# A change to a kernel

A Trainium2 kernel in Tile. Each change is traced through the code before it is run; then its result is given, and at the end why.

## The reference

~~~python
import numpy as np
import jax
import jax.numpy as jnp
def _softmax(x, axis=-1):
    return jax.nn.softmax(x, axis=axis)
def _gelu(x):
    return jax.nn.gelu(x, approximate=True)
def _silu(x):
    return jax.nn.silu(x)
def _sigmoid(x):
    return jax.nn.sigmoid(x)
def _layernorm(x, axis=-1, eps=1e-05):
    m = jnp.mean(x, axis=axis, keepdims=True)
    v = jnp.var(x, axis=axis, keepdims=True)
    return (x - m) / jnp.sqrt(v + eps)
def _scatter_add(tgt, idx, src, axis=0):
    return tgt.at[idx].add(src)
def _segment_sum(src, seg, n):
    return jax.ops.segment_sum(src, seg, n)
kernel_name = 'mk_gnn_preln_d1_gnn_r8_733625'
def setup_inputs(seed: int=0):
    np.random.seed(seed)
    _w = jnp.asarray
    def _rec_inputs():
        import jax
        import jax.numpy as jnp
        _gk = jax.random.key(seed)
        x = -0.0005963 + 1.001 * jax.random.normal(jax.random.fold_in(_gk, 1), (384, 1024), jnp.float32)
        _s = jax.random.randint(jax.random.fold_in(_gk, 2), (3072,), 0, 384, jnp.int32)
        _d = jax.random.randint(jax.random.fold_in(_gk, 3), (3072,), 0, 384, jnp.int32)
        _loop = jnp.arange(384, dtype=jnp.int32)
        src = jnp.concatenate([_s, _d, _loop])
        dst = jnp.concatenate([_d, _s, _loop])
        _o = jnp.argsort(dst, stable=True)
        src = src[_o]
        dst = dst[_o]
        edge_type_5 = jax.random.randint(jax.random.fold_in(_gk, 12), (6528,), 0, 5, jnp.int32)
        return (x, src, dst, edge_type_5)
    x, src, dst, edge_type_5 = _rec_inputs()
    def _L0_gnn_setup():
        import jax, jax.numpy as jnp
        import numpy as np
        N = 384
        E = 12288
        IN_F = 1024
        OUT_F = 1024
        H = 16
        D = OUT_F // H
        NUM_ETYPES = 4
        def _build_mask(edge_index, edge_type, edge_type_weights, dtype):
            src, dst = (edge_index[0], edge_index[1])
            w = jax.nn.softplus(edge_type_weights)
            mask = jnp.full((N, N), -jnp.inf, dtype=dtype)
            mask = mask.at[src, dst].set(w[edge_type - 1])
            diag = jnp.diagonal(mask)
            idx = jnp.arange(N)
            mask = mask.at[idx, idx].set(jnp.where(jnp.isneginf(diag), w[3], diag))
            return mask
        key = jax.random.key(seed)
        ks = jax.random.split(key, 20)
        p = lambda k, shape: jax.random.normal(k, shape, dtype=jnp.float32) * 0.02
        return {'x': jax.random.normal(ks[0], (N, IN_F), dtype=jnp.float32), 'edge_index': jax.random.randint(ks[1], (2, E), 0, N), 'edge_type': jax.random.randint(ks[2], (E,), 1, NUM_ETYPES + 1), 'edge_type_weights': jnp.ones((NUM_ETYPES,), jnp.float32) + 0.1 * jax.random.normal(ks[3], (NUM_ETYPES,), dtype=jnp.float32), 'wq': p(ks[4], (OUT_F, IN_F)), 'bq': p(ks[5], (OUT_F,)), 'wk': p(ks[6], (OUT_F, IN_F)), 'bk': p(ks[7], (OUT_F,)), 'wv': p(ks[8], (OUT_F, IN_F)), 'bv': p(ks[9], (OUT_F,)), 'wiq': p(ks[10], (OUT_F, OUT_F)), 'biq': p(ks[11], (OUT_F,)), 'wik': p(ks[12], (OUT_F, OUT_F)), 'bik': p(ks[13], (OUT_F,)), 'wiv': p(ks[14], (OUT_F, OUT_F)), 'biv': p(ks[15], (OUT_F,)), 'wo': p(ks[16], (OUT_F, OUT_F)), 'bo': p(ks[17], (OUT_F,))}
    _L0_gnn_all = _L0_gnn_setup()
    _L0_gnn_in = {k: v for k, v in _L0_gnn_all.items() if k in ('edge_type_weights', 'wq', 'bq', 'wk', 'bk', 'wv', 'bv', 'wiq', 'biq', 'wik', 'bik', 'wiv', 'biv', 'wo', 'bo')}
    del _L0_gnn_all
    return {'x': x, 'src': src, 'dst': dst, 'edge_type_5': edge_type_5, 'L0_gnn_edge_type_weights': _L0_gnn_in['edge_type_weights'], 'L0_gnn_wq': _L0_gnn_in['wq'], 'L0_gnn_bq': _L0_gnn_in['bq'], 'L0_gnn_wk': _L0_gnn_in['wk'], 'L0_gnn_bk': _L0_gnn_in['bk'], 'L0_gnn_wv': _L0_gnn_in['wv'], 'L0_gnn_bv': _L0_gnn_in['bv'], 'L0_gnn_wiq': _L0_gnn_in['wiq'], 'L0_gnn_biq': _L0_gnn_in['biq'], 'L0_gnn_wik': _L0_gnn_in['wik'], 'L0_gnn_bik': _L0_gnn_in['bik'], 'L0_gnn_wiv': _L0_gnn_in['wiv'], 'L0_gnn_biv': _L0_gnn_in['biv'], 'L0_gnn_wo': _L0_gnn_in['wo'], 'L0_gnn_bo': _L0_gnn_in['bo']}
def reference(x, src, dst, edge_type_5, L0_gnn_edge_type_weights, L0_gnn_wq, L0_gnn_bq, L0_gnn_wk, L0_gnn_bk, L0_gnn_wv, L0_gnn_bv, L0_gnn_wiq, L0_gnn_biq, L0_gnn_wik, L0_gnn_bik, L0_gnn_wiv, L0_gnn_biv, L0_gnn_wo, L0_gnn_bo):
    import jax
    import jax.numpy as jnp
    def _L0_gnn_ref(x, edge_index, edge_type, edge_type_weights, wq, bq, wk, bk, wv, bv, wiq, biq, wik, bik, wiv, biv, wo, bo):
        import jax, jax.numpy as jnp
        import numpy as np
        N = 384
        E = 12288
        IN_F = 1024
        OUT_F = 1024
        H = 16
        D = OUT_F // H
        NUM_ETYPES = 4
        def _build_mask(edge_index, edge_type, edge_type_weights, dtype):
            src, dst = (edge_index[0], edge_index[1])
            w = jax.nn.softplus(edge_type_weights)
            mask = jnp.full((N, N), -jnp.inf, dtype=dtype)
            mask = mask.at[src, dst].set(w[edge_type - 1])
            diag = jnp.diagonal(mask)
            idx = jnp.arange(N)
            mask = mask.at[idx, idx].set(jnp.where(jnp.isneginf(diag), w[3], diag))
            return mask
        q = x @ wq.T + bq
        k = x @ wk.T + bk
        v = x @ wv.T + bv
        q2 = (q @ wiq.T + biq).reshape(N, H, D).transpose(1, 0, 2)
        k2 = (k @ wik.T + bik).reshape(N, H, D).transpose(1, 0, 2)
        v2 = (v @ wiv.T + biv).reshape(N, H, D).transpose(1, 0, 2)
        mask = _build_mask(edge_index, edge_type, edge_type_weights, x.dtype)
        scale = 1.0 / np.sqrt(D).astype(np.float32)
        scores = jnp.einsum('hnd,hmd->hnm', q2, k2) * scale + mask[None]
        attn = jax.nn.softmax(scores, axis=-1)
        out = jnp.einsum('hnm,hmd->hnd', attn, v2)
        out = out.transpose(1, 0, 2).reshape(N, OUT_F)
        return out @ wo.T + bo
    edge_index = jnp.stack([src, dst])
    h = jnp.maximum(_layernorm(x, axis=-1), 0.0)
    x = x + _L0_gnn_ref(h, edge_index, edge_type_5, L0_gnn_edge_type_weights, L0_gnn_wq, L0_gnn_bq, L0_gnn_wk, L0_gnn_bk, L0_gnn_wv, L0_gnn_bv, L0_gnn_wiq, L0_gnn_biq, L0_gnn_wik, L0_gnn_bik, L0_gnn_wiv, L0_gnn_biv, L0_gnn_wo, L0_gnn_bo)
    return x
_drawn_inputs = setup_inputs
def setup_inputs(seed=0):
    import zlib
    import numpy as np
    out = dict(_drawn_inputs(seed))
    spreads = {}
    factors = {'L0_gnn_edge_type_weights': 61.398,
     'L0_gnn_wq': 8.0,
     'L0_gnn_bq': 8.0,
     'L0_gnn_wk': 8.0,
     'L0_gnn_bk': 64.0,
     'L0_gnn_bv': 7.187,
     'L0_gnn_wiq': 8.0,
     'L0_gnn_biq': 35.58,
     'L0_gnn_wik': 8.0,
     'L0_gnn_bik': 64.0,
     'L0_gnn_biv': 4.526,
     'L0_gnn_bo': 2.887}
    for name, (base, spread) in spreads.items():
        noise = np.random.default_rng([zlib.crc32(name.encode()), seed]).standard_normal(out[name].shape)
        drawn = base * np.exp(spread * noise) if base else spread * noise
        out[name] = jnp.asarray(drawn.astype(out[name].dtype))
    for name, factor in factors.items():
        out[name] = (out[name] * factor).astype(out[name].dtype)
    return out
~~~

## The kernel

This version passes the check below.

~~~python
from contextlib import ExitStack
import concourse.bass as bass
import concourse.tile as tile
from concourse import mybir
from concourse.masks import make_identity
from concourse._compat import with_exitstack
F32 = mybir.dt.float32
F32R = mybir.dt.float32r
I32 = mybir.dt.int32
AF = mybir.ActivationFunctionType
OP = mybir.AluOpType
N, D, NT, KT, NP = 384, 1024, 3, 8, 8
E = 6528
EC = E // 128
CELLS = N * N
EPS = 1e-5
@with_exitstack
def gnn_kernel(ctx: ExitStack, tc: tile.TileContext, x, edges, erows, etw, wq, wk, wv, wiq, wik, wiv, wo,
               bcol, biv, bo, out):
    nc = tc.nc
    const = ctx.enter_context(tc.tile_pool(name="const", bufs=1))
    big = ctx.enter_context(tc.tile_pool(name="big", bufs=1))
    wpool = ctx.enter_context(tc.tile_pool(name="wpool", bufs=4))
    work = ctx.enter_context(tc.tile_pool(name="work", bufs=2))
    psum = ctx.enter_context(tc.tile_pool(name="psum", bufs=2, space=bass.MemoryType.PSUM))
    dram = ctx.enter_context(tc.tile_pool(name="dram", bufs=1, space=bass.MemoryType.DRAM))
    ctx.enter_context(tc.manual_schedule())
    def bank(tag):
        return psum.tile([128, 512], F32, tag=tag, name=tag)
    def gtile(tag):
        return big.tile([128, 2, KT, N], F32R, tag=tag, name=tag)
    chunks = [("v", m) for m in range(8)] + [("q", m) for m in range(8)]
    chunks += [("iv", k) for k in range(8)] + [("k", m) for m in range(8)]
    for p in range(8):
        chunks += [("iq", p), ("ik", p)]
    chunks += [("o", k) for k in range(8)]
    W = {"v": wv, "q": wq, "k": wk, "iq": wiq, "ik": wik, "iv": wiv, "o": wo}
    raw, whl = {}, {}
    NCH = len(chunks)
    SPLIT_ENG = {}
    def load(w):
        if w >= NCH:
            return
        n, m = chunks[w]
        raw[w] = wpool.tile([128, D], F32, tag="raw", name="raw", bufs=3)
        nc.sync.dma_start(raw[w], W[n][m])
    def split(w, lo_eng=None, dst=None):
        if w >= NCH:
            return
        if dst is None:
            t = wpool.tile([128, 2, D], F32R, tag="whl", name="whl", bufs=4)
            hi, lo = t[:, 0, :], t[:, 1, :]
        else:
            hi, lo = dst
        whl[w] = (hi, lo)
        nc.scalar.activation(hi, raw[w], AF.Copy)
        (lo_eng or nc.vector).tensor_tensor(lo, raw[w], hi.bitcast(F32), OP.subtract)
    G3 = gtile("g3")
    xall = G3.bitcast(F32).rearrange("p a k n -> p (a k n)")
    xt = [xall[:, t * D:(t + 1) * D] for t in range(NT)]
    xn = [xall[:, (NT + t) * D:(NT + t + 1) * D] for t in range(NT)]
    for t in range(NT):
        nc.sync.dma_start(xt[t], x[t * 128:(t + 1) * 128, :])
    load(0)
    ert = work.tile([128, N], F32, tag="e", name="er", bufs=6)
    er = ert[:EC, :256].bitcast(I32).rearrange("p (a j) -> p a j", a=2)
    nc.sync.dma_start(er, erows)
    ed = const.tile([128, 3 * EC], I32, name="ed")
    nc.sync.dma_start(ed, edges)
    load(1)
    bc = const.tile([128, 40], F32, name="bc")
    nc.sync.dma_start(bc, bcol)
    ew = const.tile([128, 4], F32, name="ew")
    nc.sync.dma_start(ew, etw.partition_broadcast(128))
    load(2)
    ident = const.tile([128, 128], F32, name="ident")
    make_identity(nc, ident)
    upper = const.tile([128, 128], F32, name="upper")
    nc.gpsimd.memset(upper, 1.0)
    nc.gpsimd.affine_select(upper, upper, pattern=[[1, 128]], compare_op=OP.is_gt, fill=0.0, base=0,
                            channel_multiplier=-1)
    epsc = const.tile([128, 1], F32, name="epsc")
    nc.vector.memset(epsc, EPS)
    sq = const.tile([128, 1], F32, name="sq")
    nc.scalar.activation(sq, epsc, AF.Sqrt)
    hT = gtile("g1")
    lnv = [work.tile([128, 8], F32, tag="mv", name="mv", bufs=3) for _ in range(NT)]
    def ln_stats(t):
        st = work.tile([128, 2, 6], F32, tag="bn", name="bn")
        for h in range(2):
            nc.vector.bn_stats(st[:, h, :], xt[t][:, h * 512:(h + 1) * 512])
        nc.vector.bn_aggr(lnv[t][:, 0:2], st)
    def ln_sqrt(t):
        nc.scalar.activation(lnv[t][:, 3:4], lnv[t][:, 1:2], AF.Sqrt, bias=epsc)
    def ln_scale(t):
        mv = lnv[t]
        ve, sd, y, a, b, nb = (mv[:, i:i + 1] for i in range(2, 8))
        nc.vector.tensor_scalar(ve, mv[:, 1:2], EPS, None, op0=OP.add)
        nc.vector.reciprocal(y, sd)
        nc.vector.scalar_tensor_tensor(a, y, y, ve, op0=OP.mult, op1=OP.mult)
        nc.vector.tensor_scalar(a, a, -0.5, 1.5, op0=OP.mult, op1=OP.add)
        nc.vector.tensor_tensor(b, y, a, OP.mult)
        nc.vector.scalar_tensor_tensor(nb, mv[:, 0:1], -1.0, b, op0=OP.mult, op1=OP.mult)
    def ln_norm(t):
        nc.scalar.activation(xn[t], xt[t], AF.Identity, bias=lnv[t][:, 7:8], scale=lnv[t][:, 6:7])
    def ln_transpose(t):
        pss = []
        for half in range(2):
            ps = bank("st"[half])
            for j in range(4):
                k = half * 4 + j
                nc.tensor.transpose(ps[:, j * 128:(j + 1) * 128], xn[t][:, k * 128:(k + 1) * 128], ident)
            pss.append(ps)
        return pss
    def ln_hi(t, half, ps):
        hi = hT[:, 0, half * 4:half * 4 + 4, t * 128:(t + 1) * 128]
        nc.scalar.activation(hi, ps.rearrange("p (k n) -> p k n", k=4), AF.Relu)
    def ln_lo(t, half, ps):
        hi = hT[:, 0, half * 4:half * 4 + 4, t * 128:(t + 1) * 128]
        lo = hT[:, 1, half * 4:half * 4 + 4, t * 128:(t + 1) * 128]
        nc.vector.scalar_tensor_tensor(lo, ps.rearrange("p (k n) -> p k n", k=4), 0.0, hi.bitcast(F32),
                                       op0=OP.max, op1=OP.subtract)
    for i in range(36):
        ps = bank("g")
        nc.tensor.transpose(ps[:, :128], ident, ident)
    ln_stats(0)
    ln_sqrt(0)
    ln_scale(0)
    ln_stats(1)
    ln_norm(0)
    ln_sqrt(1)
    ln_scale(1)
    ln_stats(2)
    ln_sqrt(2)
    ln_norm(1)
    ln_scale(2)
    p0 = ln_transpose(0)
    ln_hi(0, 0, p0[0])
    ln_norm(2)
    ln_hi(0, 1, p0[1])
    ln_lo(0, 0, p0[0])
    ln_lo(0, 1, p0[1])
    split(0, nc.gpsimd)
    p1 = ln_transpose(1)
    ln_hi(1, 0, p1[0])
    ln_hi(1, 1, p1[1])
    ln_lo(1, 0, p1[0])
    ln_lo(1, 1, p1[1])
    p2 = ln_transpose(2)
    ln_hi(2, 0, p2[0])
    ln_hi(2, 1, p2[1])
    ln_lo(2, 0, p2[0])
    ln_lo(2, 1, p2[1])
    split(1, nc.gpsimd)
    key = const.tile([128, EC], F32, name="key")
    cnt = const.tile([128, EC], F32, name="cnt")
    val = const.tile([128, EC], F32, name="val")
    idx = const.tile([128, EC], I32, name="idx")
    w8 = const.tile([128, 12], F32, name="w8")
    tmpe = ed.bitcast(F32).rearrange("p (a c) -> p a c", a=3)
    dump = const.tile([128, 1], F32, name="dump")
    tabs = [dram.tile([CELLS + 128, 1], F32, name=f"tab{g}") for g in range(2)]
    ma = const.tile([128, NT, N], F32, name="ma")
    krow = dram.tile([EC, 128], F32, name="krow")
    PC = 17
    mbt = {}
    SPLITC = 26
    def mask_init():
        nc.vector.tensor_scalar(w8[:, 0:4], ew, 0.0, None, op0=OP.max)
        nc.vector.scalar_tensor_tensor(w8[:, 4:8], ew, -1.0, ew, op0=OP.mult, op1=OP.min)
        nc.scalar.activation(w8[:, 4:8], w8[:, 4:8], AF.Exp)
        nc.scalar.activation(w8[:, 4:8], w8[:, 4:8], AF.Ln, bias=1.0)
        nc.vector.tensor_tensor(w8[:, 4:8], w8[:, 4:8], w8[:, 0:4], OP.add)
        nc.vector.tensor_scalar(w8[:, 4:8], w8[:, 4:8], 8.0, None, op0=OP.mult)
        src, dst, ty = (tmpe[:, i, :] for i in range(3))
        nc.vector.tensor_copy(ed.bitcast(F32), ed)
        nc.vector.scalar_tensor_tensor(key, src, float(N), dst, op0=OP.mult, op1=OP.add)
        nc.vector.tensor_scalar(val, ty, 0.0, w8[:, 7:8], op0=OP.is_equal, op1=OP.mult)
        for i in range(4):
            nc.vector.tensor_scalar(src, ty, float(i + 1), w8[:, 4 + i:5 + i], op0=OP.is_equal, op1=OP.mult)
            nc.vector.tensor_tensor(val, val, src, OP.add)
        nc.gpsimd.iota(dump.bitcast(I32), pattern=[[0, 1]], base=CELLS, channel_multiplier=1)
        nc.vector.tensor_copy(w8[:, 8:9], dump.bitcast(I32))
    def key_rows():
        kr = work.tile([128, N], F32, tag="e", name="kr", bufs=6)
        kf = ert[:EC, :256].rearrange("p (a j) -> p a j", a=2)
        nc.vector.tensor_copy(kf, er)
        nc.vector.scalar_tensor_tensor(kr[:EC, :128], kf[:, 0, :], float(N), kf[:, 1, :], op0=OP.mult, op1=OP.add)
        nc.sync.dma_start(krow, kr[:EC, :128])
    rows = {}
    def key_load(g):
        t = work.tile([128, 2, NT, N], F32R, tag="pt", name="rows")
        rows[g] = t.bitcast(F32).rearrange("p a k n -> p (a k n)")[:, :PC * 128]
        nc.sync.dma_start(rows[g], krow[g * PC:(g + 1) * PC, :].rearrange("c j -> (c j)").partition_broadcast(128))
    def mask_tables():
        mbs = work.tile([128, 2, NT, N], F32R, tag="pt", name="mbs")
        mb = mbt["m"] = mbs[:, 0, :, :].bitcast(F32)
        mbt["s"] = mbs[:, 1, :, :].bitcast(I32)
        nc.vector.memset(mb, -1.0)
        nc.vector.memset(ma, -3.0e38)
        for j in range(NT):
            blk = ma[:, j, j * 128:(j + 1) * 128]
            nc.vector.tensor_scalar(blk, ident, 3.0e38, -3.0e38, op0=OP.mult, op1=OP.add)
            nc.vector.scalar_tensor_tensor(blk, ident, w8[:, 7:8], blk, op0=OP.mult, op1=OP.add)
        for g, m in enumerate((ma, mb)):
            nc.sync.dma_start(tabs[g][:CELLS, :].rearrange("(j p m) o -> p j (m o)", p=128, m=N), m)
            nc.sync.dma_start(tabs[g][CELLS:, :], m[:, 0, 0:1])
    sc_order = []
    for i in range(SPLITC):
        sc_order.append(i)
        if SPLITC + i < EC:
            sc_order.append(SPLITC + i)
    def mask_detect(c):
        g, j = divmod(c, PC)
        junk = work.tile([128, 128], mybir.dt.bfloat16, tag="junk", name="junk", bufs=1)
        nc.vector.scalar_tensor_tensor(junk, rows[g][:, j * 128:(j + 1) * 128], key[:, c:c + 1], upper,
                                       op0=OP.is_equal, op1=OP.mult, accum_out=cnt[:, c:c + 1])
    def mask_index(cs):
        t0 = tmpe[:, 0, cs]
        nc.vector.tensor_scalar(t0, key[:, cs], -1.0, w8[:, 8:9], op0=OP.mult, op1=OP.add)
        nc.vector.scalar_tensor_tensor(t0, cnt[:, cs], 0.5, t0, op0=OP.is_gt, op1=OP.mult)
        nc.vector.tensor_tensor(t0, t0, key[:, cs], OP.add)
        nc.vector.tensor_copy(idx[:, cs], t0)
    def mask_scatter(i):
        c = sc_order[i]
        nc.gpsimd.indirect_dma_start(out=tabs[0 if c < SPLITC else 1],
                                     out_offset=bass.IndirectOffsetOnAxis(ap=idx[:, c:c + 1], axis=0),
                                     in_=val[:, c:c + 1], in_offset=None)
    def mask_finish():
        for g, m in enumerate((ma, mbt["m"])):
            nc.sync.dma_start(m, tabs[g][:CELLS, :].rearrange("(j p m) o -> p j (m o)", p=128, m=N))
    def mask_select():
        nc.vector.tensor_scalar(mbt["s"], mbt["m"], 0.0, None, op0=OP.is_ge)
        nc.vector.copy_predicated(ma, mbt["s"], mbt["m"])
    def mm3(ps, lhi, llo, rhi, rlo, first, last):
        nc.tensor.matmul(ps, lhi, rhi, start=first, stop=False)
        nc.tensor.matmul(ps, lhi, rlo, start=False, stop=False)
        nc.tensor.matmul(ps, llo, rhi, start=False, stop=last)
    def colmm(ps, w, src, k):
        hi, lo = whl[w]
        mm3(ps[:, :N], hi[:, k * 128:(k + 1) * 128], lo[:, k * 128:(k + 1) * 128],
            src[:, 0, k, :], src[:, 1, k, :], k == 0, k == KT - 1)
    def evac(ps, hi, lo, bias):
        nc.scalar.activation(hi, ps[:, :N], AF.Identity, bias=bias)
        nc.vector.scalar_tensor_tensor(lo, ps[:, :N], bias, hi.bitcast(F32), op0=OP.add, op1=OP.subtract)
    w = 0
    pend = []
    def flush():
        while pend:
            pend.pop(0)()
    def slot_head(w):
        load(w + 3)
        flush()
        split(w + 2)
    def proj(src, dst, bidx, extra=None):
        nonlocal w
        for m in range(8):
            slot_head(w)
            ps = bank("g")
            for k in range(KT):
                colmm(ps, w, src, k)
            pend.append(lambda ps=ps, m=m: evac(ps, dst[:, 0, m, :], dst[:, 1, m, :],
                                                bc[:, bidx * 8 + m:bidx * 8 + m + 1]))
            if extra:
                extra(m)
            w += 1
    def extra_v(m):
        if m == 0:
            key_rows()
            key_load(0)
            key_load(1)
            mask_init()
        elif m <= 5:
            if m == 3:
                key_load(2)
            for c in range(11 * (m - 1), min(EC, 11 * m)):
                mask_detect(c)
            if m == 5:
                mask_index(slice(0, EC))
        elif m == 6:
            mask_tables()
        else:
            biv_load()
            scatters(4)
    nsc = [0]
    def scatters(n):
        for _ in range(n):
            if nsc[0] < EC:
                mask_scatter(nsc[0])
                nsc[0] += 1
    bivs = {}
    def biv_load():
        t = work.tile([128, 2, 2, N], F32R, tag="ks", name="bivt")
        bivs["b"] = t.bitcast(F32).rearrange("p a k n -> p (a k n)")[:, 0:D]
        nc.sync.dma_start(bivs["b"], biv.partition_broadcast(128))
    vT = gtile("g2")
    proj(hT, vT, 2, extra_v)
    qT = gtile("g3")
    proj(hT, qT, 0, lambda m: scatters(3))
    vhl = big.tile([128, NT, NP, 4, 64], F32R, tag="g4", name="vhl")
    accs = [bank("stasta"[i]) for i in range(6)]
    for k in range(8):
        slot_head(w)
        hi, lo = whl[w]
        for t in range(NT):
            for h in range(2):
                mm3(accs[t * 2 + h], vT[:, 0, k, t * 128:(t + 1) * 128], vT[:, 1, k, t * 128:(t + 1) * 128],
                    hi[:, h * 512:(h + 1) * 512], lo[:, h * 512:(h + 1) * 512], k == 0, k == KT - 1)
        scatters(3)
        w += 1
    def v2_evac(i):
        t, h = divmod(i, 2)
        tv = work.tile([128, 4, 2, 64], F32, tag="tv", name="tv")
        nc.vector.tensor_tensor(tv.rearrange("p a b c -> p (a b c)"), accs[i], bivs["b"][:, h * 512:(h + 1) * 512], OP.add)
        hi = vhl[:, t, h * 4:h * 4 + 4, 0:4:3, :]
        nc.scalar.activation(hi, tv, AF.Copy)
        nc.vector.tensor_tensor(vhl[:, t, h * 4:h * 4 + 4, 1:3, :], tv, hi.bitcast(F32), OP.subtract)
    def extra_k(m):
        if 0 < m <= 6:
            pend.append(lambda: v2_evac(m - 1))
        scatters(1)
        if m == 5:
            mask_finish()
        if m == 7:
            pend.append(mask_select)
    kT = gtile("g2")
    proj(hT, kT, 1, extra_k)
    flush()
    ao = gtile("g1")
    stacks = {}
    gps = {}
    def qk_done(w):
        n, p = chunks[w]
        nat = work.tile([128, 2, N], F32R, tag="nat", name="nat", bufs=2)
        evac(gps[w], nat[:, 0, :], nat[:, 1, :], bc[:, (3 if n == "iq" else 4) * 8 + p:(3 if n == "iq" else 4) * 8 + p + 1])
        nf = nat.bitcast(F32)
        if n == "iq":
            qs = work.tile([128, 2, N], F32R, tag="qs", name="qs")
            qf = qs.bitcast(F32)
            nc.sync.dma_start(qf[0:64, 0, :], nf[0:64, 0, :])
            nc.sync.dma_start(qf[64:128, 0, :], nf[0:64, 1, :])
            nc.sync.dma_start(qf[0:64, 1, :], nf[64:128, 1, :])
            nc.sync.dma_start(qf[64:128, 1, :], nf[64:128, 0, :])
            stacks["q", p] = qs
        else:
            ks = work.tile([128, 2, 2, N], F32R, tag="ks", name="ks")
            kf = ks.bitcast(F32)
            for o in range(2):
                for r in range(2):
                    nc.sync.dma_start(kf[r * 64:(r + 1) * 64, o, :, :], nf[o * 64:(o + 1) * 64, :, :])
            stacks["k", p] = ks
    def fill_qk():
        nonlocal w
        lo_sel = 0
        for p in range(8):
            for n in ("iq", "ik"):
                load(w + 3)
                if pendq:
                    pendq.pop(0)()
                split_late(w + 2)
                gps[w] = bank("g")
                src = qT if n == "iq" else kT
                for k in range(KT):
                    colmm(gps[w], w, src, k)
                    yield 3
                pendq.append(lambda w=w: qk_done(w))
                w += 1
        pendq.pop(0)()
    pendq = []
    W0 = 32
    WO = NCH - 8
    def split_late(w2):
        if w2 >= NCH:
            return
        split(w2, nc.gpsimd if w2 % 2 else None)
    otile = {}
    oacc = {}
    def wo_prep(k):
        if k < 2:
            return
        if k == 4:
            otile[0] = gtile("g3").rearrange("p a k n -> p (a k n)")
        if k == 7:
            otile[1] = gtile("g2").rearrange("p a k n -> p (a k n)")
        dst = None
        if k >= 4:
            g, b = otile[0 if k < 7 else 1], (k - 4) * 2048 if k < 7 else 0
            dst = (g[:, b:b + 1024], g[:, b + 1024:b + 2048])
        split(WO + k, None, dst)
    def omm(t, h, k):
        hi, lo = whl[WO + k]
        mm3(oacc[t, h], ao[:, 0, k, t * 128:(t + 1) * 128], ao[:, 1, k, t * 128:(t + 1) * 128],
            hi[:, h * 512:(h + 1) * 512], lo[:, h * 512:(h + 1) * 512], k == 0, k == KT - 1)
    def fill_o():
        for h in range(2):
            oacc[0, h] = bank("g")
        for k in range(7):
            if k < 6:
                wo_prep(k + 2)
            if k + 3 < 8 and k >= 0:
                load_o(k + 3)
            for h in range(2):
                omm(0, h, k)
                yield 4
    def load_o(k):
        if WO + k not in raw:
            load(WO + k)
    st_ps, es, sts, tps, pts, avs, aof = {}, {}, {}, {}, {}, {}, {}
    S = 48
    def do_S(i):
        h, t = divmod(i, 3)
        p, o = divmod(h, 2)
        qs, ks = stacks["q", p], stacks["k", p]
        ps = st_ps[i] = bank("s")
        for s in range(2):
            nc.tensor.matmul(ps[:, :N], qs[:, o, t * 128:(t + 1) * 128], ks[:, o, s, :], start=(s == 0), stop=(s == 1))
    def do_ttr(i):
        t = i % 3
        e = es[i] = work.tile([128, N], F32, tag="e", name="e", bufs=6)
        s = sts[i] = work.tile([128, 4], F32, tag="s", name="s", bufs=8)
        nc.vector.tensor_tensor_reduce(e, st_ps.pop(i)[:, :N], ma[:, t, :], -0.125, 3.0e38, OP.add, OP.min, s[:, 0:1])
    def do_exp(i):
        s = sts[i]
        nc.scalar.activation(es[i], es[i], AF.Exp, bias=s[:, 0:1], scale=-1.0, accum_out=s[:, 1:2])
    def do_norm(i):
        s = sts[i]
        nc.vector.reciprocal(s[:, 2:3], s[:, 1:2])
        nc.gpsimd.tensor_tensor(es[i], es[i], s[:, 2:3].to_broadcast([128, N]), OP.mult)
    def do_T(i):
        ps = tps[i] = bank("t")
        for k in range(3):
            nc.tensor.transpose(ps[:, k * 128:(k + 1) * 128], es[i][:, k * 128:(k + 1) * 128], ident)
    def do_pt(i):
        h, t = divmod(i, 3)
        if t == 0:
            pts[h] = work.tile([128, 2, 3, N], F32R, tag="pt", name="pt")
        hi = pts[h][:, 0, :, t * 128:(t + 1) * 128]
        lo = pts[h][:, 1, :, t * 128:(t + 1) * 128]
        pv = tps.pop(i)[:, :N].rearrange("p (k n) -> p k n", k=3)
        nc.scalar.activation(hi, pv, AF.Copy)
        nc.vector.tensor_tensor(lo, pv, hi.bitcast(F32), OP.subtract)
    def do_A(h):
        p, o = divmod(h, 2)
        ps = avs[h] = bank("a")
        for k in range(3):
            for s in range(2):
                nc.tensor.matmul(ps[:, :N], vhl[:, k, p, 2 * o:2 * o + 2, :], pts[h][:, s, k, :],
                                 start=(k == 0 and s == 0), stop=(k == 2 and s == 1))
    def do_ao(h):
        p, o = divmod(h, 2)
        if o == 0:
            aof[p] = work.tile([128, N], F32, tag="aof", name="aof")
        tmp = work.tile([128, N], F32, tag="aot", name="aot", bufs=1)
        ps = avs.pop(h)
        m, l = slice(o * 64, o * 64 + 64), slice(64 - o * 64, 128 - o * 64)
        nc.scalar.activation(tmp[m, :], ps[l, :N], AF.Copy)
        nc.vector.tensor_tensor(aof[p][m, :], ps[m, :N], tmp[m, :], OP.add)
    def do_aos(h):
        p = h // 2
        nc.scalar.activation(ao[:, 0, p, :], aof[p], AF.Copy)
        nc.gpsimd.tensor_tensor(ao[:, 1, p, :], aof[p], ao[:, 0, p, :].bitcast(F32), OP.subtract)
    LT, LA = 5, 7
    fq = fill_qk()
    fo = fill_o()
    state = {"gen": fq}
    credit = [0.0]
    def fill(n):
        credit[0] += n
        while credit[0] > 0:
            try:
                credit[0] -= next(state["gen"])
            except StopIteration:
                credit[0] = 0.0
                return
    fill(72)
    per_step = 8
    acc = 0.0
    for i in range(S + LA + 4):
        if i < 41:
            fill(per_step // 2)
        elif i == 41:
            fill(999)
            state["gen"] = fo
            wo_prep(0)
        if i >= 42:
            fill(4)
        if i < S:
            do_S(i)
        if i < 41:
            fill(per_step - per_step // 2)
        if 0 <= i - LT < S:
            do_T(i - LT)
        j = i - LA
        if j >= 2 and (j - 2) % 3 == 0 and (j - 2) // 3 < 16:
            do_A((j - 2) // 3)
        if 0 <= i - LT - 1 < S:
            do_pt(i - LT - 1)
        if 0 <= i - 1 < S:
            do_ttr(i - 1)
        if 0 <= i - 2 < S:
            do_exp(i - 2)
        if 0 <= i - 3 < S:
            do_norm(i - 3)
        if j >= 3 and (j - 3) % 3 == 0 and (j - 3) // 3 < 16:
            do_ao((j - 3) // 3)
        if j >= 4 and (j - 4) % 6 == 3:
            do_aos((j - 4) // 3)
    fill(999)
    bot = work.tile([128, 2, 2, N], F32R, tag="ks", name="bot")
    bob = bot.bitcast(F32).rearrange("p a k n -> p (a k n)")[:, 0:D]
    nc.sync.dma_start(bob, bo.partition_broadcast(128))
    xb = []
    for t in range(NT):
        r = wpool.tile([128, D], F32, tag="raw", name="raw", bufs=3)
        nc.sync.dma_start(r, x[t * 128:(t + 1) * 128, :])
        nc.gpsimd.tensor_tensor(r, r, bob, OP.add)
        xb.append(r)
    def finish(t, h):
        y = work.tile([128, 512], F32, tag="tv", name="y")
        nc.vector.tensor_tensor(y, oacc[t, h], xb[t][:, h * 512:(h + 1) * 512], OP.add)
        nc.sync.dma_start(out[t * 128:(t + 1) * 128, h * 512:(h + 1) * 512], y)
    omm(0, 0, 7)
    omm(0, 1, 7)
    finish(0, 0)
    finish(0, 1)
    for i, (t, h) in enumerate(((1, 0), (1, 1), (2, 0), (2, 1))):
        oacc[t, h] = bank("stst"[i])
        for k in range(8):
            omm(t, h, k)
        finish(t, h)
def kernel(x, src, dst, edge_type_5, L0_gnn_edge_type_weights, L0_gnn_wq, L0_gnn_bq, L0_gnn_wk, L0_gnn_bk,
           L0_gnn_wv, L0_gnn_bv, L0_gnn_wiq, L0_gnn_biq, L0_gnn_wik, L0_gnn_bik, L0_gnn_wiv, L0_gnn_biv,
           L0_gnn_wo, L0_gnn_bo):
    import numpy as np
    import concourse.bacc as bacc
    from concourse.bass_utils import run_bass_kernel_spmd
    def rows(w):
        return np.ascontiguousarray(np.asarray(w).reshape(8, 128, 8, 128).transpose(0, 3, 2, 1)).reshape(8, 128, 1024)
    def cols(w):
        return np.ascontiguousarray(np.asarray(w).T).reshape(8, 128, 1024)
    ins = {
        "x": np.asarray(x),
        "edges": np.ascontiguousarray(np.concatenate(
            [np.asarray(a).reshape(EC, 128).T for a in (src, dst, edge_type_5)], axis=1)),
        "erows": np.ascontiguousarray(np.stack([np.asarray(a).reshape(EC, 128) for a in (src, dst)], axis=1)),
        "etw": np.asarray(L0_gnn_edge_type_weights),
        "wq": rows(L0_gnn_wq), "wk": rows(L0_gnn_wk), "wv": rows(L0_gnn_wv),
        "wiq": rows(L0_gnn_wiq), "wik": rows(L0_gnn_wik),
        "wiv": cols(L0_gnn_wiv), "wo": cols(L0_gnn_wo),
        "bcol": np.ascontiguousarray(np.concatenate(
            [np.asarray(b).reshape(8, 128).T for b in (L0_gnn_bq, L0_gnn_bk, L0_gnn_bv, L0_gnn_biq, L0_gnn_bik)],
            axis=1)),
        "biv": np.asarray(L0_gnn_biv), "bo": np.asarray(L0_gnn_bo),
    }
    nc = bacc.Bacc("TRN2", target_bir_lowering=False, num_devices=1)
    arrays, args = {}, []
    for name, a in ins.items():
        arrays[f"in_{name}_dram"] = a
        args.append(nc.dram_tensor(f"in_{name}_dram", a.shape, mybir.dt.from_np(a.dtype), kind="ExternalInput").ap())
    args.append(nc.dram_tensor("out_0_dram", (N, D), F32, kind="ExternalOutput").ap())
    with tile.TileContext(nc) as tc:
        gnn_kernel(tc, *args)
    r = run_bass_kernel_spmd(nc, [arrays], core_ids=[0])
    return r.results[0]["out_0_dram"]
~~~

## The check

Each version is built for the chip and then run in the instruction-level simulator with its race detector on. The run must end, and the outputs must be finite and agree with the reference within bounds. A version can fail by a data race, a semaphore race, a deadlock, NaN or inf, wrong values, a read of memory that it has not written, or a refusal by the build. The simulator fills memory that was never written with NaN and refuses most reads of bytes that still belong to an earlier tile. Tile gives a tile its slot at its first write; tiles of one tag take their slots in the order in which the code first writes them, while other ready work may be reordered; a deadlock over slots is found when the kernel is built.

## Change 1, to the kernel above

~~~diff
--- before.py
+++ after.py
@@ -196,8 +196,8 @@
         mbs = work.tile([128, 2, NT, N], F32R, tag="pt", name="mbs")
         mb = mbt["m"] = mbs[:, 0, :, :].bitcast(F32)
         mbt["s"] = mbs[:, 1, :, :].bitcast(I32)
-        nc.vector.memset(mb, -1.0)
-        nc.vector.memset(ma, -3.0e38)
+        nc.gpsimd.memset(mb, -1.0)
+        nc.gpsimd.memset(ma, -3.0e38)
         for j in range(NT):
             blk = ma[:, j, j * 128:(j + 1) * 128]
             nc.vector.tensor_scalar(blk, ident, 3.0e38, -3.0e38, op0=OP.mult, op1=OP.add)
@@ -212,7 +212,7 @@
             sc_order.append(SPLITC + i)
     def mask_detect(c):
         g, j = divmod(c, PC)
-        junk = work.tile([128, 128], mybir.dt.bfloat16, tag="junk", name="junk", bufs=1)
+        junk = work.tile([128, 128], mybir.dt.bfloat16, tag="junk", name="junk", bufs=2)
         nc.vector.scalar_tensor_tensor(junk, rows[g][:, j * 128:(j + 1) * 128], key[:, c:c + 1], upper,
                                        op0=OP.is_equal, op1=OP.mult, accum_out=cnt[:, c:c + 1])
     def mask_index(cs):
@@ -270,18 +270,22 @@
             key_load(0)
             key_load(1)
             mask_init()
-        elif m <= 5:
-            if m == 3:
-                key_load(2)
-            for c in range(11 * (m - 1), min(EC, 11 * m)):
-                mask_detect(c)
-            if m == 5:
-                mask_index(slice(0, EC))
-        elif m == 6:
+        else:
+            detect(m)
+    def detect(s):
+        if s == 4:
+            key_load(2)
+        for c in range(5 * (s - 1), min(EC, 5 * s)):
+            mask_detect(c)
+        if s == 8:
             mask_tables()
-        else:
+        if s == 11:
+            mask_index(slice(0, EC))
             biv_load()
-            scatters(4)
+    def extra_q(m):
+        detect(8 + m)
+        if m > 3:
+            scatters(3)
     nsc = [0]
     def scatters(n):
         for _ in range(n):
@@ -296,7 +300,7 @@
     vT = gtile("g2")
     proj(hT, vT, 2, extra_v)
     qT = gtile("g3")
-    proj(hT, qT, 0, lambda m: scatters(3))
+    proj(hT, qT, 0, extra_q)
     vhl = big.tile([128, NT, NP, 4, 64], F32R, tag="g4", name="vhl")
     accs = [bank("stasta"[i]) for i in range(6)]
     for k in range(8):
~~~

### Trace

1. The hunks, in order.
 - `mask_tables`: the memsets of `mb` (tag "pt", first half of `mbs`) and of `ma` (const) move from `nc.vector` to `nc.gpsimd`.
 - `mask_detect`: tag "junk" goes from 1 to 2 slots of 128 bf16.
 - `extra_v`: for m = 1..7 it now only calls `detect(m)`. The calls of `mask_index`, `mask_tables`, `biv_load` and `scatters(4)` leave it.
 - New `detect(s)`: five chunks per call, `key_load(2)` at s = 4, `mask_tables` at s = 8, `mask_index` and `biv_load` at s = 11.
 - New `extra_q(m)`: `detect(8 + m)`, and `scatters(3)` only for m > 3.
 - The q projection passes `extra_q` where it passed `lambda m: scatters(3)`.

2. Memsets. Both targets are SBUF tiles, and the Trainium skill bars GpSimd from PSUM only, so the operands are legal. The next accesses to `ma` are the Vector ops on `blk`, a cross-engine write after write on a tile that Tile tracks. Both tables then go to DRAM through `nc.sync.dma_start(tabs[g][:CELLS, :]...`, which reads `ma` and `mb` and so follows the writers. `mbt["s"]` is still first written by `mask_select`. This hunk closes.

3. Junk. One more slot costs 128 × 2 = 256 bytes per partition. Nothing reads `junk`; the result is in `cnt[:, c:c + 1]`. Closed.

4. Chunk coverage. `range(5 * (s - 1), min(EC, 5 * s))` with EC = 51 gives 0..4 at s = 1, 35..39 at s = 8 and only 50 at s = 11. `extra_v` supplies s = 1..7 and `extra_q(0..3)` supplies s = 8..11. For s = 12..15 the range is empty (at s = 12, 55 to 51). Every column of `cnt` is written before `mask_index(slice(0, EC))`, which also sits at s = 11, after the loop. `key` and `w8` come from `mask_init` at m = 0. No unwritten read arises here.

5. Slots of tag "pt", which has two. The first writes run rows[0], rows[1], rows[2], mbs. Chunk 16 is the last reader of rows[0], since `divmod(16, 17)` is (0, 16), and chunk 33 is the last of rows[1]. At s = 4 `key_load(2)` is written before the loop over chunks 15..19, so the DMA into rows[2] needs a slot that chunks 15 and 16 still hold. Can that lock up? Those two chunks are Vector instructions needing rows[0], `key`, `upper`, `cnt` and `junk`, all produced earlier; neither needs rows[2] nor any later Sync DMA. The Sync DMA waits for Vector, and Vector does not wait for it. Under the stated rule that other ready work may be reordered around a first write, chunks 15 and 16 proceed and free the slot. `tc.manual_schedule()` is a call whose body is left out; if it forced one global order this line would be stuck. No cycle is present in the dependencies themselves.

6. The fourth tile. `mask_tables` runs at s = 8 after chunks 35..39, so chunk 33 (s = 7, chunks 30..34) is already written and rows[1] can be released. Chunks 40..50 read rows[2] at `c = 34..50`, the other slot. `mbs` then lives to `mask_select` in the k projection, ahead of the attention `pt` tiles. Closed.

7. `biv_load`. Tag "ks" gets `bivt` at `extra_q(3)`; its readers are the `v2_evac` calls in the k projection, later in the code, and the next "ks" tiles come in `qk_done`. Closed.

8. Scatter inputs. The first `scatters(3)` is now at `extra_q(4)`, after `idx` (s = 11, m = 3) and after the table stores (s = 8, m = 0). `val` dates from `mask_init`. The data are present, and the order through the DRAM tiles `tabs` is tracked by Tile.

9. Scatter count. All 51 chunks have to be scattered before `mask_finish` copies the tables back. Before the change: 4 in `extra_v(7)`, 8 × 3 = 24 in the q projection, 8 × 3 = 24 in the iv loop. That is 52, capped to 51 by `if nsc[0] < EC`, so all were out before the k projection began.
 After the change: 0 in `extra_v`; 4 × 3 = 12 in `extra_q` for m = 4..7; 24 in the iv loop, making 36. In `extra_k`, `scatters(1)` precedes `if m == 5: mask_finish()`, so m = 0..5 adds 6, making 42. Then m = 6 and 7 raise `nsc[0]` to 44. Is there any later call? `scatters` is called only in `extra_q`, the iv loop and `extra_k`; `do_S` and the fill generators do not call it.
 So 42 of 51 scatters precede the read-back, two come after it, and seven never happen.

10. Which chunks. `sc_order` is 0, 26, 1, 27, and so on. Position 42 is chunk 21, 43 is chunk 47, 48 is chunk 24, 49 is chunk 50 and 50 is chunk 25. Missing from the read-back are chunks 21..25 and 47..50: nine chunks, 1152 of 6528 edges.

11. Effect on values. A cell not scattered keeps its initial value: -3.0e38 in `ma` off the diagonal, -1.0 in `mb`. `mask_select` copies `mb` only where it is at or above 0, so the missing cells stay at about -3e38 and `do_exp` gives them weight 0. Could a duplicate in another chunk fill the cell? `mask_detect` with `upper` works within one chunk's row, so it supplies nothing across chunks. Every edge in a missing chunk whose (src, dst) pair does not recur elsewhere is lost.
 The reference gives these cells softplus weights, with `edge_type_weights` multiplied by 61.398, and attends to them. Dropping about a sixth of the edges changes many softmax rows, and so `out`.

12. Could the loss show as NaN instead? Each diagonal cell was initialised with `w8[:, 7:8]` in `mask_tables`, so each row keeps a finite maximum and the sum stays positive. The table cells are all initialised. The result is finite.

13. Weighing. The certain fault is the lost scatters: 42 done when `mask_finish` reads, on every schedule. Less certain is a refusal over the "pt" slot in step 5, which would come earlier at build time but needs a schedule that will not let chunks 15 and 16 pass `key_load(2)`. No race or unwritten read was found. The forecast is a finished run with finite, wrong outputs.

Verdict before the run: it gives wrong values (chance of passing: 3 in 100).

### Result

The version gave wrong values.

~~~text
output 0 (384, 1024): relative error 8.500e-02 (under 2e-2 is asked for); farthest at (196, 403): -0.024248071014881134 for 0.6501585245132446
~~~

## Trying a fix

Step 9 found it: 42 of the 51 scatters precede `mask_finish`. The relative error 8.500e-02 against 2e-2, with -0.0242 for 0.6502 at (196, 403), is finite and wrong, as lost edges give. Doubling the count in `extra_q`, where `idx` is ready, supplies the missing ones.

~~~diff
--- before.py
+++ after.py
@@ -286,5 +286,5 @@
         detect(8 + m)
         if m > 3:
-            scatters(3)
+            scatters(6)
     nsc = [0]
     def scatters(n):
~~~

The q projection now issues 4 × 6 = 24 scatters and the iv loop 24, making 48. `extra_k` adds the last three at m = 0, 1 and 2, before `mask_finish` at m = 5, and the cap stops at 51. Each table keeps its chunk order, and no tile grows. The remaining risk is a second value fault hidden behind the lost edges; coverage of the detections and the table stores give no sign of one. Chance of passing: 94 in 100.

The patched version passed the check.

The run confirms that all 51 scatters before `mask_finish` bring the values within bounds; the patched version was not run on a chip. The patch cures the fault and keeps every part of the change. It gives up the even pace of three scatters per trip: `extra_q` now issues six in each of its last four trips. `scatters(5)` in the iv loop would reach the cap as well, by 12 + 40, but was not run.

## Why change 1 failed

The deciding rule comes from the code: every chunk must be scattered before `mask_finish` copies the tables back, since nothing later brings a late edge into `ma` or `mb`. Before the change, the calls up to the end of the iv loop already summed to 52, above the cap, so the `scatters(1)` calls in `extra_k` had nothing left to issue. A chip would be harmed too: seven scatters are absent from the program and two follow the read-back (not run).

The trace in hindsight. Step 9 decided it by its count of scatters ahead of the read-back, and step 10 named the right nine chunks. The result settles step 5's doubt: the build went through, so `key_load(2)` ahead of chunks 15 and 16 did not lock the "pt" slots. That step rested partly on the left-out body of `tc.manual_schedule()`. The patched version keeps that order and passes. Step 12's finite output is borne out by the message.

To carry over. When a change moves work that is issued a few pieces per loop trip, add up the pieces at every remaining call site that comes before the first consumer, and compare the total with the count that the consumer needs.
